# A change to a kernel

A Trainium2 kernel in raw Bass. Each change is traced through the code before it is run; then its result is given, and at the end why.

## The inputs

The reference program's inputs, by name, type and shape:

~~~text
L0_attn_x: float32 [4, 512, 128]
L0_attn_Wq: float32 [128, 128]
L0_attn_Wk: float32 [128, 128]
L0_attn_Wv: float32 [128, 128]
L0_attn_Wo: float32 [128, 128]
L0_ffn_router_w: float32 [128, 8]
L0_ffn_w1: float32 [8, 128, 128]
L0_ffn_w2: float32 [8, 128, 128]
L0_ffn_shared_gate_up: float32 [128, 256]
L0_ffn_shared_down: float32 [128, 128]
L0_ffn_shared_gate_w: float32 [128, 1]
~~~

## The kernel

This version passes the check below. Parts that the changes do not touch are left out, as marked.

~~~python
import concourse.bass as bass
from concourse import mybir
from contextlib import ExitStack
def macaron_block(nc: bass.Bass, x, w1, w2, gate_up, down, router, wq, wk, wv, wo,
                  q_const, k_const, least, causal, ident, ident_b, out):
    f32, f32r, bf16 = mybir.dt.float32, mybir.dt.float32r, mybir.dt.bfloat16
    i32 = mybir.dt.int32
    ALU, ACT, AX = mybir.AluOpType, mybir.ActivationFunctionType, mybir.AxisListType
    P = 128
    B, S, D = x.shape
    E, _, F = w1.shape
    NT = S // P
    H, HD = 16, D // 16
    NP = H // 2
    GH = 4
    NG = H // GH
    C = E + 1
    PARTS = 3
    PROD = 6 * HD
    ROWS_S, ROWS_T = PROD + 6, PROD + 9
    VW = 32
    RW = 10
    EPS = 1e-5
    SPAN = P * (NT * (NT + 1) // 2)
    WID = [S - P * kt for kt in range(NT)]
    ctx = ExitStack()
    with ctx:
        def sb(name, shape, dt=f32):
            return ctx.enter_context(nc.sbuf_tensor(name, shape, dt))
        def sem(name):
            return ctx.enter_context(nc.semaphore(name))
        NW = E * F + 2 * F + 3 * D
# ... lines 33 to 35 left out
        w2_sb = sb("w2_sb", [P, C, D])
        wo_sb = sb("wo_sb", [P, D])
        id_f, id_b = sb("id_f", [P, P]), sb("id_b", [P, P], bf16)
        least_lead = sb("least_lead", [P, E, E])
        causal_sb, masked_s = sb("causal_sb", [P, S]), sb("masked_s", [P, 4, S])
        X = sb("X", [P, B * NT, D])
        stats, mv, rstd = sb("stats", [P, NT, 6]), sb("mv", [P, NT, 2]), sb("rstd", [P, NT])
        vhalf, inverse_root = sb("vhalf", [P, NT]), sb("inverse_root", [P, NT])
        XN = sb("XN", [P, 2, NT, D])
        XH, XL = sb("XH", [P, 3, S], f32r), sb("XL", [P, 3, S], f32r)
# ... lines 46 to 57 left out
        QA = [sb(f"QA{i}", [P, NP, S], bf16) for i in range(2)]
        KA = [sb(f"KA{i}", [P, NP, S], bf16) for i in range(2)]
        VA = [sb(f"VA{i}", [P, NT, H, VW]) for i in range(2)]
        smax = sb("smax", [P, 2, GH, NT])
        smax_rest = sb("smax_rest", [P, GH, NT])
        smax3 = sb("smax3", [P, NT, GH, PARTS], bf16)
        smaxT = sb("smaxT", [GH * PARTS, 2, S], bf16)
        probs = [sb(f"probs{i}", [P, GH, SPAN]) for i in range(2)]
        OT = sb("OT", [P, S])
        rden = sb("rden", [P, NT, GH])
        AO = sb("AO", [P, NT, D])
        AT = sb("AT", [P, S])
        scratch = nc.dram_tensor("qk_scratch", [2, B, P, 6, S], bf16, kind="Internal").ap()
        banks = [ctx.enter_context(nc.psum_tensor(f"bank{i}", [P, S], f32)) for i in range(8)]
        Y_BANK, M0, M1 = banks[3:6], banks[6], banks[7]
        T_BANK, O_BANK, MISC = [banks[3], banks[4], banks[1]], banks[5], banks[6]
        ld_x = [sem(f"ld_x{b}") for b in range(B)]
        ld_w = [sem(f"ld_weights{k}") for k in range(5)]
        ld_mask, ld_c, ld_cf, ld_w2, ld_ac = sem("ld_mask"), sem("ld_c"), sem("ld_cf"), sem("ld_w2"), sem("ld_ac")
        w_high, w_split = sem("w_high"), sem("w_split")
        va_set = sem("va_set")
        mv_ready, root_ready = sem("mv_ready"), sem("root_ready")
        xn_ready, xt_ready, xh_ready, xl_ready = sem("xn_ready"), sem("xt_ready"), sem("xh_ready"), sem("xl_ready")
        lg_ready, shift_ready, ex_ready = sem("lg_ready"), sem("shift_ready"), sem("ex_ready")
        sm_ready, lead_ready, above_ready = sem("sm_ready"), sem("lead_ready"), sem("above_ready")
        coef_ready = sem("coef_ready")
        h_ready, act_ready, up_used = sem("h_ready"), sem("act_ready"), sem("up_used")
        y_ready, y_used = sem("y_ready"), sem("y_used")
        side_scaled, side_added, x_ffn3 = sem("side_scaled"), sem("side_added"), sem("x_ffn3")
        qk_ready, qk_high, qk_sub = sem("qk_ready"), sem("qk_high"), sem("qk_sub")
        mid_qk, parts_ready = sem("mid_qk"), sem("parts_ready")
        v_ready, v_sb = sem("v_ready"), sem("v_sb")
        scr_q, scr_k = sem("scr_q"), sem("scr_k")
        rows_ready = [[sem(f"rows_ready{i}_{g}") for g in range(NG)] for i in range(2)]
        aot_ready, at_sb, wo_ready, x_att = sem("aot_ready"), sem("at_sb"), sem("wo_ready"), sem("x_att")
        s_ready, s_used = sem("s_ready"), sem("s_used")
        nm3_ready, nmt_ready, nmt_sb = sem("nm3_ready"), sem("nmt_ready"), sem("nmt_sb")
        nm_rows = [sem("nm_rows0"), sem("nm_rows1")]
        t_ready, exp_done, masked = sem("t_ready"), sem("exp_done"), sem("masked")
        pv_ready, ot_sb, ott_ready, ott_used = sem("pv_ready"), sem("ot_sb"), sem("ott_ready"), sem("ott_used")
        stored = sem("stored")
        dve_chain, pool_chain = sem("dve_chain"), sem("pool_chain")
        block = ctx.enter_context(nc.Block())
        HID = E + 2
        LATER = (((0, 2), None), ((1, 0), (0, 3)), (None, (1, 1)), (None, (1, 2))), \
                (((2, 2), None), ((2, 3), None), (None, None), (None, None))
        XN_STEP = {2: 1}
        CUTS = ((0, 2 * F), (2 * F, 6 * F), (6 * F, (E + 2) * F), ((E + 2) * F, NW))
        NU = 10
        ORDER = ((0, 0), (0, 1), (0, 2), (1, 0), (0, 3), (1, 1), (1, 2), (1, 3), (2, 0), (2, 1), (2, 2), (2, 3))
        def ln_index(kind, b):
            return ORDER.index((kind, b))
        EARLY = 2 * NU
        EARLY_STEPS = {(2, 7): 1, (2, 8): 2, (3, 0): 2, (3, 1): 2, (3, 2): 1, (3, 3): 2, (3, 4): 2, (3, 5): 2,
                       (3, 6): 2, (3, 7): 2, (3, 8): 2}
        SIDE = tuple(C * (B - 1) + n for n in (1, 3, 5, 7))
        def y_count(i):
            return i - sum(s < i for s in SIDE)
        def score_bank(u):
            return banks[(2, 7)[u % 2]] if u < EARLY else banks[(2, 7, 0)[(u - EARLY) % 3]]
        def early_scores(j, n):
            first = sum(EARLY_STEPS[k] for k in EARLY_STEPS if k < (j, n))
            return [divmod(u, NU) for u in range(first, first + EARLY_STEPS.get((j, n), 0))]
        def h_slot(i):
            return i % (2 if B - 2 <= i // HID < B else 3)
        def h_previous(i):
            return max((k for k in range(max(0, i - 4), i) if h_slot(k) == h_slot(i)), default=None)
        def score_units(g):
            heads = [GH * g + k for k in (1, 0, 3, 2)]
            return ([[(0, h, 3)] for h in heads] + [[(3 * P, h, 0), (0, h, 2)] for h in heads]
                    + [[(0, h, 1), (2 * P, h + 2, 1)] for h in heads[:2]])
        def prob_units(g):
            heads = range(GH * g, GH * g + GH)
            return ([[(0, h, 0)] for h in heads] + [[(0, h, 3), (P, h, 1)] for h in heads]
                    + [[(0, h, 2), (2 * P, h + 2, 2)] for h in heads[:2]])
        POS = {0: 0, 3: 512, 1: 640, 2: 1024}
        NGT = B * NG
        STEPS = range(0, NGT + 1)
        QK_SCALE = (float(HD) ** -0.5, 1.0)
        XT_AT, VALUES_AT = {0: 2, 5: 3}, {4: 2, 8: 3}
        def projected_at(n, phase):
            return XT_AT.get(n + 1 - phase)
        OUT_SLOT = 7
        VALUE_SLOTS = ((0, 2), (1, 9))
        LAST_LN = 3
        XT_TAIL = ((NGT - 2, 4), (NGT - 1, 3))
        def batch_done(n):
            b, rest = divmod(n - 5, NG)
            return b if rest == 0 and 0 <= b < B else None
        @block.sync
        def _(sp):
            for t in (0, 1):
                sp.dma_start(X[:, t, :], x[0, t * P:(t + 1) * P, :]).then_inc(ld_x[0], 16)
            sp.dma_start(w_raw[:, 0:2 * F].rearrange("p (e f) -> p e f", f=F),
                         w1[0:2].rearrange("e d f -> d e f")).then_inc(ld_w[1], 16)
            sp.dma_start(w_raw[:, 2 * F:6 * F].rearrange("p (e f) -> p e f", f=F),
                         w1[2:6].rearrange("e d f -> d e f")).then_inc(ld_w[2], 16)
            sp.dma_start(w2_sb[:, 0:E, :], w2.rearrange("e f d -> f e d")).then_inc(ld_w2, 16)
            sp.dma_start(w_raw[:, 6 * F:E * F].rearrange("p (e f) -> p e f", f=F),
                         w1[6:E].rearrange("e d f -> d e f")).then_inc(ld_w[3], 16)
            sp.dma_start(w_raw[:, E * F:(E + 2) * F], gate_up).then_inc(ld_w[3], 16)
            sp.dma_start(w2_sb[:, E, :], down).then_inc(ld_w2, 16)
            for b in range(1, B):
                sp.dma_start(X[:, b * NT:(b + 1) * NT, :], x[b].rearrange("(t p) d -> p t d", p=P)).then_inc(ld_x[b], 16)
            for i, w in enumerate((wq, wk, wv)):
                sp.dma_start(w_raw[:, (E + 2) * F + i * D:(E + 2) * F + (i + 1) * D], w).then_inc(ld_w[4], 16)
            sp.dma_start(id_b[:, :], ident_b).then_inc(ld_ac, 16)
            sp.dma_start(wo_sb[:, :], wo).then_inc(ld_ac, 16)
            sp.dma_start(causal_sb[:, :], causal).then_inc(ld_mask, 16)
            for i in range(2):
                for par in range(2):
                    sp.dma_start(QA[i][64 * par + PROD:64 * par + PROD + 6, :, :], q_const[par]).then_inc(ld_ac, 16)
                    sp.dma_start(KA[i][64 * par + PROD:64 * par + PROD + 9, :, :], k_const[par]).then_inc(ld_ac, 16)
            def write_parts(b, i):
                sp.wait_ge(parts_ready, 2 * b + i + 1)
                part, dst = qk_parts[:, b % 2, i], scratch[i, b]
                if i == 0:
                    sp.dma_start(dst[:, 0:3, :], part[:, 0, :].unsqueeze(1).broadcast_to([P, 3, S])).then_inc(scr_q, 16)
                    sp.dma_start(dst[:, 3:5, :], part[:, 1, :].unsqueeze(1).broadcast_to([P, 2, S])).then_inc(scr_q, 16)
                    sp.dma_start(dst[:, 5, :], part[:, 2, :]).then_inc(scr_q, 16)
                else:
                    sp.dma_start(dst[:, 0:3, :], part[:, 0:3, :]).then_inc(scr_k, 16)
                    sp.dma_start(dst[:, 3:5, :], part[:, 0:2, :]).then_inc(scr_k, 16)
                    sp.dma_start(dst[:, 5, :], part[:, 0, :]).then_inc(scr_k, 16)
            def read_rows(G):
                b, g = divmod(G, NG)
                if b >= 2:
                    sp.wait_ge(t_ready, NU * (G - 2 * NG + 1))
                pairs = slice(GH // 2 * g, GH // 2 * (g + 1))
                for i, (scr, to) in enumerate(((scr_q, QA), (scr_k, KA))):
                    sp.wait_ge(scr, 48 * (b + 1))
                    rows = scratch[i, b].rearrange("(pair par d) s n -> par d s pair n", par=2, d=HD)
                    for par in range(2):
                        sp.dma_start(to[b % 2][64 * par:64 * par + PROD, pairs, :],
                                     rows[par][:, :, pairs, :].rearrange("d s pair n -> (d s) pair n")).then_inc(rows_ready[b % 2][g], 16)
            def maximum_rows(G):
                b, g = divmod(G, NG)
                sp.wait_ge(nmt_sb, G + 1)
                for hh in range(GH):
                    h = GH * g + hh
                    sp.dma_start(QA[b % 2][64 * (h % 2) + ROWS_S:64 * (h % 2) + ROWS_T, h // 2, :],
                                 smaxT[PARTS * hh:PARTS * (hh + 1), G % 2, :]).then_inc(nm_rows[G % 2], 16)
            write_parts(0, 0)
            write_parts(0, 1)
            for G in range(NG):
                read_rows(G)
            write_parts(1, 0)
            maximum_rows(0)
            write_parts(1, 1)
            for n in STEPS:
                if 0 <= n + 1 < NGT:
                    maximum_rows(n + 1)
                if n + NG < NGT:
                    read_rows(n + NG)
                if (b := projected_at(n, 2)) is not None:
                    write_parts(b, 0)
                if (b := projected_at(n, 3)) is not None:
                    write_parts(b, 1)
            for b in range(B):
                sp.wait_ge(y_used, y_count(C * (B + b + 1)))
                sp.dma_start(out[b].rearrange("(t p) d -> p t d", p=P), X[:, b * NT:(b + 1) * NT, :]).then_inc(stored, 16)
            sp.wait_ge(stored, 16 * B)
        @block.gpsimd
        def _(pool):
            count = [0]
            def link(ins):
                count[0] += 1
                ins.then_inc(pool_chain, 1)
                pool.wait_ge(pool_chain, count[0])
            def inverse_deviation():
                link(nc.gpsimd.tensor_scalar(vhalf[:, :], mv[:, :, 1], EPS, None, ALU.add))
                return nc.gpsimd.tensor_tensor(rstd[:, :], vhalf[:, :], inverse_root[:, :], ALU.pow)
            def layer_norm(n, b):
                pool.wait_ge(mv_ready, n + 1)
                link(inverse_deviation())
                if n >= 2:
                    pool.wait_ge(xt_ready, n - 1)
                link(nc.gpsimd.tensor_tensor(XN[:, n % 2], X[:, b * NT:(b + 1) * NT, :],
                                             mv[:, :, 0:1].broadcast_to([P, NT, D]), ALU.subtract))
                nc.gpsimd.tensor_tensor(XN[:, n % 2], XN[:, n % 2], rstd[:, :].unsqueeze(2).broadcast_to([P, NT, D]),
                                        ALU.mult).then_inc(xn_ready, 1)
            def route(j):
                pool.wait_ge(sm_ready, j + 1)
                other = ex[:, :, :].unsqueeze(2).broadcast_to([P, NT, E, E])
                own = ex[:, :, :].unsqueeze(3).broadcast_to([P, NT, E, E])
                nc.gpsimd.tensor_tensor(lead[:, :, :, :], other, own, ALU.subtract).then_inc(lead_ready, 1)
                pool.wait_ge(above_ready, j)
                half = E // 2
# ... lines 246 to 251 left out
                if j >= 2:
                    pool.wait_ge(y_used, y_count(C * (j - 1)))
                if j - 2 == B - 1:
                    pool.wait_ge(side_scaled, len(SIDE))
# ... lines 256 to 258 left out
            def add_side(k):
                pool.wait_ge(side_scaled, k + 1)
                if k >= 2:
                    pool.wait_ge(side_added, k - 1)
                nc.gpsimd.tensor_tensor(side[:, 0], side[:, 0], side[:, 1 + (k - 1) % 2], ALU.add).then_inc(side_added, 1)
            def finish_ffn3():
                pool.wait_ge(side_added, len(SIDE) - 1)
                pool.wait_ge(y_used, y_count(C * B))
                xt = X[:, (B - 1) * NT:B * NT, :]
                nc.gpsimd.tensor_tensor(xt, xt, side[:, 0], ALU.add).then_inc(x_ffn3, 1)
            def ffn(kind):
                for b in range(B):
                    before, after = LATER[kind][b]
                    if kind == 0 and b == 2:
                        low_qk(0, 0)
                        low_qk(0, 1)
                    if before:
                        layer_norm(ln_index(*before), before[1])
                    if kind == 0 and b == B - 1:
                        split_smax(0)
                        low_qk(1, 0)
                        add_side(1)
                        low_qk(1, 1)
                        add_side(2)
                    if b + 1 < B:
                        route(B * kind + b + 1)
                    if after:
                        layer_norm(ln_index(*after), after[1])
                    if kind == 0 and b == B - 1:
                        add_side(3)
                        split_smax(1)
                        finish_ffn3()
# ... lines 291 to 298 left out
            def low_qk(b, i):
                pool.wait_ge(mid_qk, 2 * b + i + 1)
                nc.gpsimd.tensor_tensor(qk_parts[:, b % 2, i, 2, :], qk_rest[:, i, :], qk_parts[:, b % 2, i, 1, :],
                                        ALU.subtract).then_inc(parts_ready, 1)
            def split_smax(G):
                pool.wait_ge(s_used, NU * (G + 1))
                if G >= 1:
                    pool.wait_ge(nmt_ready, G)
                m = smax[:, G % 2].rearrange("p h t -> p t h")
                r = smax_rest[:, :, :].rearrange("p h t -> p t h")
                link(nc.gpsimd.tensor_copy(smax3[:, :, :, 0], m))
                link(nc.gpsimd.tensor_tensor(r, m, smax3[:, :, :, 0], ALU.subtract))
                link(nc.gpsimd.tensor_copy(smax3[:, :, :, 1], r))
                nc.gpsimd.tensor_tensor(smax3[:, :, :, 2], r, smax3[:, :, :, 1], ALU.subtract).then_inc(nm3_ready, 1)
            def mask(G, tiles):
                for kt, need in tiles:
                    pool.wait_ge(exp_done, NU * G + need)
                    blk = probs[G % 2][:, :, POS[kt]:POS[kt] + P]
                    nc.gpsimd.affine_select(out=blk, in_=blk, compare_op=ALU.is_ge, fill=0.0, base=0,
                                            pattern=[[0, GH], [1, P]], channel_multiplier=-1).then_inc(masked, 1)
            ffn(0)
            for n in STEPS:
                if 0 <= n < NGT:
                    mask(n, ((0, 4), (3, 8), (1, 8)))
                for k in range(2):
                    if (b := projected_at(n, 2 + k)) is not None:
                        low_qk(b, k)
                if 0 <= n + 2 < NGT:
                    split_smax(n + 2)
                if 0 <= n < NGT:
                    mask(n, ((2, 10),))
                if n == LAST_LN:
                    layer_norm(ln_index(1, B - 1), B - 1)
                if n == NGT - 6:
                    layer_norm(ln_index(2, 0), 0)
                if n == NGT - 4:
                    layer_norm(ln_index(2, 1), 1)
            route(B)
            ffn(1)
        @block.scalar
        def _(ac):
            for t in (2, 3):
                ac.dma_start(X[:, t, :], x[0, t * P:(t + 1) * P, :]).then_inc(ld_x[0], 16)
            ac.dma_start(id_f[:, :], ident).then_inc(ld_c, 16)
            ac.dma_start(rt_raw[:, :], router).then_inc(ld_w[0], 16)
            ac.dma_start(least_lead[:, :, :], least.partition_broadcast(P)).then_inc(ld_cf, 16)
            def high_weights(k):
                ac.wait_ge(ld_w[k], 16 * (1, 1, 1, 2, 3)[k])
                if k == 0:
                    nc.scalar.activation(rt_parts[:, 0:RW], rt_raw[:, :], ACT.Copy).then_inc(w_high, 1)
                else:
                    c = slice(*CUTS[k - 1])
                    nc.scalar.activation(w_hi[:, c], w_raw[:, c], ACT.Copy).then_inc(w_high, 1)
            def split_xt(n):
                ac.wait_ge(xt_ready, n + 1)
                nc.scalar.activation(XH[:, n % 3, :], M0[:, :], ACT.Copy).then_inc(xh_ready, 1)
            def silu(i):
                j, n = divmod(i, C)
                ac.wait_ge(h_ready, HID * j + n + 1)
                if i >= 3:
                    ac.wait_ge(y_ready, i - 2)
                nc.scalar.activation(act[:, i % 3, :], banks[h_slot(HID * j + n)][:, :], ACT.Silu).then_inc(act_ready, 1)
            def router_silu(j):
                ac.wait_ge(shift_ready, j + 1)
                if j >= 1:
                    ac.wait_ge(coef_ready, j)
                nc.scalar.activation(th[:, :], lg[:, :, E],
                                     ACT.Tanh, scale=0.5).then_inc(ex_ready, 1)
                nc.scalar.activation(sl[:, :, :], shifted[:, :, :], ACT.Silu).then_inc(ex_ready, 1)
            def ffn(kind):
                for b in range(B):
                    j = B * kind + b
                    for n in range(C):
                        if j != B or n > 1:
                            silu(C * j + n)
                        if C * j + n - 1 in SIDE:
                            scale_side(SIDE.index(C * j + n - 1))
                        if b + 1 < B:
                            if n == XN_STEP.get(j, 0) + 1 and j != B:
                                split_xt(ln_index(2 * kind, b + 1))
                            if n == XN_STEP.get(j, 0) + 4:
                                router_silu(j + 1)
                        if j == B - 3 and n == 3:
                            high_weights(4)
                        if (j, n) in PROJECT_ACT:
                            part, *of = PROJECT_ACT[j, n]
                            part(*of)
                        if n == 3 and j == B:
                            copy_at(B - 1)
            def scale_side(k):
                i = SIDE[k]
                j, n = divmod(i, C)
                ac.wait_ge(y_ready, i + 1)
                if k == 0:
                    ac.wait_ge(coef_ready, j + 1)
                if k >= 3:
                    ac.wait_ge(side_added, k - 2)
                dst = side[:, 0 if k == 0 else 1 + (k - 1) % 2]
                for t in range(NT):
# ... lines 398 to 400 left out
            def high_qk(b, i):
                ac.wait_ge(qk_ready, 2 * b + i + 1)
                if b >= 2:
                    ac.wait_ge((scr_q, scr_k)[i], 48 * (b - 1))
                nc.scalar.activation(qk_parts[:, b % 2, i, 0, :], MISC[:, :], ACT.Copy, scale=QK_SCALE[i]).then_inc(qk_high, 1)
            def middle_qk(b, i):
                ac.wait_ge(qk_sub, 2 * b + i + 1)
                nc.scalar.activation(qk_parts[:, b % 2, i, 1, :], qk_rest[:, i, :], ACT.Copy).then_inc(mid_qk, 1)
            def values(b):
                ac.wait_ge(v_ready, b + 1)
                ac.wait_ge(va_set, 2)
                if b >= 2:
                    ac.wait_ge(pv_ready, NG * (b - 1))
                nc.scalar.activation(VA[b % 2][:, :, :, 0:HD],
                                     M0[:, :].rearrange("p (t h d) -> p t h d", t=NT, d=HD), ACT.Copy).then_inc(v_sb, 1)
            def exps(G, i):
                u = NU * G + i
                ac.wait_ge(t_ready, u + 1)
                if i == 0 and G >= 2:
                    ac.wait_ge(pv_ready, G - 1)
                a = prob_units(G % NG)[i]
                head = a[0][1] - GH * (G % NG)
# ... lines 423 to 430 left out
            def copy_smax(G):
                ac.wait_ge(nmt_ready, G + 1)
                if G >= 2:
                    ac.wait_ge(nm_rows[G % 2], 64 * (G // 2))
                nc.scalar.activation(smaxT[:, G % 2, :], MISC[0:GH * PARTS, 0:S // 2].bitcast(bf16), ACT.Copy).then_inc(nmt_sb, 1)
            def copy_out(G):
                ac.wait_ge(pv_ready, G + 1)
                if G >= 1:
                    ac.wait_ge(ott_ready, G)
                nc.scalar.activation(OT[:, :], O_BANK[:, :], ACT.Copy).then_inc(ot_sb, 1)
            def copy_at(b):
                ac.wait_ge(aot_ready, b + 1)
                if b >= 1:
                    ac.wait_ge(wo_ready, b)
                nc.scalar.activation(AT[:, :], M0[:, :], ACT.Copy).then_inc(at_sb, 1)
            PROJECT_ACT = {(1, 5): (split_xt, ln_index(1, 0)), (1, 7): (high_qk, 0, 0), (1, 8): (middle_qk, 0, 0),
                           (2, 0): (high_qk, 0, 1), (2, 1): (middle_qk, 0, 1),
                           (3, 3): (split_xt, ln_index(1, 1)), (3, 4): (high_qk, 1, 0), (3, 5): (middle_qk, 1, 0),
                           (3, 6): (copy_smax, 0), (3, 7): (high_qk, 1, 1), (3, 8): (middle_qk, 1, 1)}
            def load_table(k, function):
                nc.scalar.activation(table[:, k:k + 1], rt_raw[:, 0:1], function)
            ac.wait_ge(ld_w[0], 16)
            load_table(0, ACT.Silu)
            for k in range(2):
                high_weights(k)
            split_xt(0)
            for k in range(2, 4):
                high_weights(k)
            router_silu(0)
            ffn(0)
            load_table(1, ACT.Exp)
            for n in STEPS:
                for i in range(NU):
                    if 0 <= n < NGT:
                        exps(n, i)
                    if (n, i) in VALUE_SLOTS:
                        values(VALUE_SLOTS.index((n, i)))
                    if i == 3 and 0 <= n + 1 < NGT:
                        copy_smax(n + 1)
                    if (b := projected_at(n, 1)) is not None:
                        if i == 9:
                            split_xt(ln_index(1, b))
                    for k in range(2):
                        if (b := projected_at(n, 2 + k)) is not None:
# ... lines 475 to 492 left out
        def _(v):
            count = [0]
            def link(ins):
                count[0] += 1
                ins.then_inc(dve_chain, 1)
                v.wait_ge(dve_chain, count[0])
            def moments(kind, b):
                n = ln_index(kind, b)
                if n >= 1:
                    v.wait_ge(xn_ready, n)
                if kind == 0:
                    v.wait_ge(ld_x[b], 64 if b == 0 else 16)
                elif kind == 1:
                    v.wait_ge(y_used, y_count(C * (b + 1)))
                    if b == B - 1:
                        v.wait_ge(x_ffn3, 1)
                else:
                    v.wait_ge(x_att, b + 1)
                for t in range(NT):
                    i = nc.vector.bn_stats(stats[:, t, :], X[:, b * NT + t, :])
                link(i)
                for t in range(NT):
                    i = nc.vector.bn_aggr(mv[:, t, :], stats[:, t, :])
                i.then_inc(mv_ready, 1)
            def split_xt(n):
                v.wait_ge(xh_ready, n + 1)
                nc.vector.tensor_tensor(XL[:, n % 3, :], M0[:, :], XH[:, n % 3, :], ALU.subtract).then_inc(xl_ready, 1)
            halves = M1[:, 0:2 * RW * NT].rearrange("p (t a e) -> p t a e", a=2, e=RW)
            def router_shift(j):
                v.wait_ge(lg_ready, j + 1)
                if j >= 1:
                    v.wait_ge(ex_ready, 2 * j)
                link(nc.vector.tensor_copy(low[:, :, :], halves[:, :, 1, 0:C]))
                link(nc.vector.tensor_tensor(lg[:, :, :], halves[:, :, 0, 0:C], low[:, :, :], ALU.add))
                link(nc.vector.tensor_reduce(nmx[:, :], lg[:, :, 0:E], AX.X, ALU.max, negate=True))
                nc.vector.scalar_tensor_tensor(shifted[:, :, :], lg[:, :, 0:E], -1.0,
                                        nmx[:, :].unsqueeze(2).broadcast_to([P, NT, E]), ALU.add, ALU.add).then_inc(shift_ready, 1)
            def route_exp(j):
                v.wait_ge(ex_ready, 2 * (j + 1))
                if j >= 1:
                    v.wait_ge(coef_ready, j)
                link(nc.vector.tensor_tensor(rest[:, :, :], shifted[:, :, :], sl[:, :, :], ALU.subtract))
                link(nc.vector.reciprocal(rest[:, :, :], rest[:, :, :]))
                link(nc.vector.tensor_tensor(ex[:, :, :], sl[:, :, :], rest[:, :, :], ALU.mult))
                link(nc.vector.tensor_reduce(ssum[:, :], ex[:, :, :], AX.X, ALU.add))
                nc.vector.reciprocal(rsum[:, :], ssum[:, :]).then_inc(sm_ready, 1)
            def route_above(j):
                v.wait_ge(lead_ready, j)
                nc.vector.tensor_tensor(above[:, :, :, :], lead[:, :, :, :],
                                        least_lead[:, :, :].unsqueeze(1).broadcast_to([P, NT, E, E]),
                                        ALU.is_gt).then_inc(above_ready, 1)
            def first_route():
                other = ex[:, :, :].unsqueeze(2).broadcast_to([P, NT, E, E])
                own = ex[:, :, :].unsqueeze(3).broadcast_to([P, NT, E, E])
                link(nc.vector.tensor_tensor(lead[:, :, :, :], other, own, ALU.subtract))
                v.wait_ge(ld_cf, 16)
                link(nc.vector.tensor_tensor(above[:, :, :, :], lead[:, :, :, :],
# ... lines 550 to 553 left out
                nc.vector.tensor_scalar(coef[:, 0, :, E], th[:, :], 1.0, 0.25, ALU.add, ALU.mult)
                v.wait_ge(sm_ready, 1)
                nc.vector.tensor_tensor(coef[:, 0, :, 0:E], kept[:, :, :],
                                        rsum[:, :].unsqueeze(2).broadcast_to([P, NT, E]), ALU.mult).then_inc(coef_ready, 1)
            def gate_up(j):
                i = C * j + E
                v.wait_ge(act_ready, i + 1)
                v.wait_ge(h_ready, HID * (j + 1))
                if j >= 1:
                    v.wait_ge(y_ready, C * j)
                nc.vector.tensor_tensor(gated[:, :], act[:, i % 3, :], banks[h_slot(HID * j + E + 1)][:, :],
                                        ALU.mult).then_inc(up_used, 1)
            def accumulate(i):
                j, n = divmod(i, C)
                b = j % B
                v.wait_ge(y_ready, i + 1)
                if n == 0:
                    v.wait_ge(coef_ready, j + 1)
                    if j >= B:
                        v.wait_ge(x_att, b + 1)
                if i >= 1:
                    v.wait_ge(y_used, y_count(i))
                for t in range(NT):
                    m = nc.vector.scalar_tensor_tensor(X[:, b * NT + t, :], Y_BANK[i % 3][:, t * P:(t + 1) * P],
                                                       coef[:, j % 2, t, n:n + 1], X[:, b * NT + t, :], ALU.mult, ALU.add)
                m.then_inc(y_used, 1)
            def ffn(kind):
                for b in range(B):
                    j = B * kind + b
                    for n in range(C):
                        if n == C - 2:
                            gate_up(j)
                        if C * j + n not in SIDE:
                            accumulate(C * j + n)
                        if b + 1 < B:
                            late = XN_STEP.get(j, 0)
                            if n == late and j != B:
                                split_xt(ln_index(2 * kind, b + 1))
                            if n == late + 2:
                                router_shift(j + 1)
                            if n == late + 3:
                                route_exp(j + 1)
                            if n == min(late + 6, C - 1):
                                route_above(j + 1)
                        if n == 4 and j == B - 3:
                            low_weights(4)
                        if j == B and n == 0:
                            normalise(NGT - 1)
                        if j == B and n == 5:
                            add_attention(B - 1)
                        if (j, n) in PROJECT_DVE:
                            part, *of = PROJECT_DVE[j, n]
                            part(*of)
                        before, after = LATER[kind][b]
                        if before and n == 1:
                            moments(*before)
                        if after and n == 6:
                            moments(*after)
                        for G, i in early_scores(j, n):
                            maxima(G, i)
            def rest_qk(b, i):
                v.wait_ge(qk_high, 2 * b + i + 1)
                if b >= 1:
                    v.wait_ge(parts_ready, 2 * (b - 1) + i + 1)
                nc.vector.scalar_tensor_tensor(qk_rest[:, i, :], MISC[:, :], QK_SCALE[i], qk_parts[:, b % 2, i, 0, :],
                                               ALU.mult, ALU.subtract).then_inc(qk_sub, 1)
            def low_weights(k):
                v.wait_ge(w_high, k + 1)
                if k == 0:
                    nc.vector.tensor_tensor(rt_parts[:, RW:2 * RW], rt_raw[:, :], rt_parts[:, 0:RW], ALU.subtract).then_inc(w_split, 1)
                else:
                    c = slice(*CUTS[k - 1])
                    nc.vector.tensor_tensor(w_lo[:, c], w_raw[:, c], w_hi[:, c], ALU.subtract).then_inc(w_split, 1)
            def maxima(G, i):
                u = NU * G + i
# ... lines 629 to 642 left out
            def normalise(G):
                g = G % NG
                v.wait_ge(ott_ready, G + 1)
                o = MISC[:, :].rearrange("p (t h c) -> p t h c", t=NT, h=GH)
                link(nc.vector.reciprocal(rden[:, :, :], o[:, :, :, HD]))
                if g == 0 and G >= NG:
                    v.wait_ge(aot_ready, G // NG)
                dst = AO[:, :, GH * HD * g:GH * HD * (g + 1)].rearrange("p t (h d) -> p t h d", d=HD)
                i = nc.vector.tensor_tensor(dst, o[:, :, :, 0:HD], rden[:, :, :].unsqueeze(3).broadcast_to([P, NT, GH, HD]),
                                            ALU.mult)
                i.then_inc(ott_used, 1)
            def add_attention(b):
                v.wait_ge(wo_ready, b + 1)
                xt = X[:, b * NT:(b + 1) * NT, :]
                nc.vector.tensor_tensor(xt, xt, M0[:, :].rearrange("p (t d) -> p t d", t=NT), ALU.add).then_inc(x_att, 1)
            PROJECT_DVE = {(1, 4): (split_xt, ln_index(1, 0)), (1, 6): (rest_qk, 0, 0), (1, 8): (rest_qk, 0, 1),
                           (3, 2): (split_xt, ln_index(1, 1)), (3, 3): (rest_qk, 1, 0), (3, 7): (rest_qk, 1, 1)}
            moments(0, 0)
            v.wait_ge(root_ready, 1)
            for t in range(NT):
                i = nc.vector.tensor_scalar(XN[:, 0, t, :], X[:, t, :], mv[:, t, 0:1], rstd[:, t:t + 1],
                                            ALU.subtract, ALU.mult)
            i.then_inc(xn_ready, 1)
            low_weights(0)
            low_weights(1)
            split_xt(0)
            low_weights(2)
            moments(0, 1)
            router_shift(0)
            low_weights(3)
            route_exp(0)
            first_route()
            ffn(0)
            for n in STEPS:
                for i in range(NU):
                    if 0 <= n + 2 < NGT:
                        maxima(n + 2, i)
                    if i == OUT_SLOT and 0 <= n - 2 < NGT:
                        normalise(n - 2)
                    if n == LAST_LN and i == 6:
                        moments(1, B - 1)
                    if (b := projected_at(n, 1)) is not None:
                        if i == 9:
                            split_xt(ln_index(1, b))
                    for k in range(2):
                        if (b := projected_at(n, 2 + k)) is not None and i == 5:
# ... lines 689 to 701 left out
            ffn(1)
        @block.tensor
        def _(pe):
            def three_pass(dst, w_h, w_l, m_h, m_l):
                nc.tensor.matmul(dst, w_h, m_h, start=True, stop=False)
                nc.tensor.matmul(dst, w_h, m_l, start=False, stop=False)
                return nc.tensor.matmul(dst, w_l, m_h, start=False, stop=True)
            last_use = [None]
            def take_misc(used, value):
                if last_use[0]:
                    pe.wait_ge(*last_use[0])
                last_use[0] = (used, value)
            def transpose_xn(n, used, value):
                pe.wait_ge(xn_ready, n + 1)
                take_misc(used, value)
                for t in range(NT):
                    i = nc.tensor.transpose(M0[:, t * P:(t + 1) * P], XN[:, n % 2, t, :], id_f[:, :])
                i.then_inc(xt_ready, 1)
            def logits(j, n):
                pe.wait_ge(xl_ready, n + 1)
                if j >= 1:
                    pe.wait_ge(shift_ready, j)
                for t in range(NT):
                    c = slice(t * P, (t + 1) * P)
                    dst = M1[:, 2 * RW * t:2 * RW * (t + 1)]
                    nc.tensor.matmul(dst, XH[:, n % 3, c], rt_parts[:, :], start=True, stop=False)
                    i = nc.tensor.matmul(dst, XL[:, n % 3, c], rt_parts[:, :], start=False, stop=True)
                i.then_inc(lg_ready, 1)
            def hidden(j, n):
                i = HID * j + n
                ln = ln_index(2 * (j // B), j % B)
                if n == 0:
                    pe.wait_ge(xl_ready, ln + 1)
                if j == 0 and n in (0, 2, 6):
                    pe.wait_ge(w_split, {0: 2, 2: 3, 6: 4}[n])
                if (previous := h_previous(i)) is not None:
                    jj, nn = divmod(previous, HID)
                    if nn == E + 1:
                        pe.wait_ge(up_used, jj + 1)
                    else:
                        pe.wait_ge(act_ready, C * jj + nn + 1)
                c = slice(n * F, (n + 1) * F)
                three_pass(banks[h_slot(i)][:, :], w_hi[:, c], w_lo[:, c], XH[:, ln % 3, :], XL[:, ln % 3, :]).then_inc(h_ready, 1)
            def combine(j, n):
                i = C * j + n
                if n == E:
                    pe.wait_ge(up_used, j + 1)
                else:
                    pe.wait_ge(act_ready, i + 1)
                if i >= 3:
                    if i - 3 in SIDE:
                        pe.wait_ge(side_scaled, SIDE.index(i - 3) + 1)
                    else:
                        pe.wait_ge(y_used, y_count(i - 2))
                if j == 0 and n == 0:
                    pe.wait_ge(ld_w2, 32)
                if j == B and n == 2:
                    pe.wait_ge(ot_sb, NGT)
                for t in range(NT):
                    r = slice(t * P, (t + 1) * P)
                    a = gated[:, r] if n == E else act[:, i % 3, r]
                    m = nc.tensor.matmul(Y_BANK[i % 3][:, r], a, w2_sb[:, n, :], start=True, stop=True)
                m.then_inc(y_ready, 1)
            def ffn(kind):
                for b in range(B):
                    j, ln = B * kind + b, ln_index(2 * kind, b)
                    if j == 0:
                        hidden(j, 0)
                        hidden(j, 1)
                    for n in range(C):
                        if n + 2 < HID:
                            hidden(j, n + 2)
                        elif b + 1 < B:
                            hidden(j + 1, 0)
                            hidden(j + 1, 1)
                        combine(j, n)
                        if b + 1 < B:
                            nxt, late = ln_index(2 * kind, b + 1), XN_STEP.get(j, 0)
                            if n == late and j != B:
                                transpose_xn(nxt, xl_ready, nxt + 1)
                            if n == late + 2:
                                logits(j + 1, nxt)
                        if (j, n) in PROJECT_PE:
                            if (j, n) == (1, 6):
                                pe.wait_ge(w_split, 5)
                            part, *of = PROJECT_PE[j, n]
                            part(*of)
                        for G, k in early_scores(j, n):
                            score_pair(G - 2, k)
                        if j == B:
                            if n == 0:
                                transpose_out(NGT - 1)
                            if n == 2:
                                transpose_ao(B - 1)
                            if n == 4:
                                output(B - 1)
            def project(b, i):
                ln = ln_index(1, b)
                pe.wait_ge(xl_ready, ln + 1)
                take_misc(qk_sub, 2 * b + i + 1)
                c = slice((E + 2) * F + i * D, (E + 2) * F + (i + 1) * D)
                three_pass(MISC[:, :], w_hi[:, c], w_lo[:, c], XH[:, ln % 3, :], XL[:, ln % 3, :]).then_inc(qk_ready, 1)
            def values(b):
                ln = ln_index(1, b)
                c = slice((E + 2) * F + 2 * D, (E + 2) * F + 3 * D)
                take_misc(v_sb, b + 1)
                for t in range(NT):
                    r = slice(t * P, (t + 1) * P)
                    m = three_pass(MISC[:, r], XH[:, ln % 3, r], XL[:, ln % 3, r], w_hi[:, c], w_lo[:, c])
                m.then_inc(v_ready, 1)
# ... lines 812 to 835 left out
            def transpose_smax(G):
                pe.wait_ge(nm3_ready, G + 1)
                take_misc(nmt_sb, G + 1)
                dst = MISC[0:GH * PARTS, 0:S // 2].bitcast(bf16)
                for t in range(NT):
                    i = nc.tensor.transpose(dst[:, t * P:(t + 1) * P], smax3[:, t, :, :].rearrange("p h a -> p (h a)"), id_b[:, :])
                i.then_inc(nmt_ready, 1)
# ... lines 843 to 860 left out
            def score_pair(n, i):
                t = scores_t_steps(n, i) if 0 <= n < NGT else iter((0, 0))
                s = score_steps(n + 2, i) if 0 <= n + 2 < NGT else iter((0, 0))
                for _ in range(2):
                    next(t)
                    next(s)
            PIECES = ((0, 0, 256), (0, 256, 512), (3, 384, 512), (1, 128, 512), (2, 256, 512))
            PIECE_SLOTS = (2, 3, 5, 6, 8)
# ... lines 869 to 884 left out
            def transpose_out(G):
                pe.wait_ge(ot_sb, G + 1)
                take_misc(ott_used, G + 1)
                for t in range(NT):
                    i = nc.tensor.transpose(MISC[:, t * P:(t + 1) * P], OT[:, t * P:(t + 1) * P], id_f[:, :])
                i.then_inc(ott_ready, 1)
            def transpose_ao(b):
                pe.wait_ge(ott_used, NG * (b + 1))
                take_misc(at_sb, b + 1)
                for t in range(NT):
                    i = nc.tensor.transpose(MISC[:, t * P:(t + 1) * P], AO[:, t, :], id_f[:, :])
                i.then_inc(aot_ready, 1)
            def output(b):
                take_misc(x_att, b + 1)
                for t in range(NT):
                    m = nc.tensor.matmul(MISC[:, t * P:(t + 1) * P], AT[:, t * P:(t + 1) * P], wo_sb[:, :], start=True, stop=True)
                m.then_inc(wo_ready, 1)
            ln0, ln1 = ln_index(1, 0), ln_index(1, 1)
            PROJECT_PE = {(1, 4): (transpose_xn, ln0, xl_ready, ln0 + 1), (1, 6): (project, 0, 0), (1, 8): (project, 0, 1),
                          (3, 2): (transpose_xn, ln1, xl_ready, ln1 + 1), (3, 3): (project, 1, 0), (3, 5): (transpose_smax, 0),
                          (3, 6): (project, 1, 1)}
            pe.wait_ge(ld_c, 16)
            transpose_xn(0, xl_ready, 1)
            pe.wait_ge(w_split, 1)
            logits(0, 0)
            ffn(0)
            pe.wait_ge(up_used, B)
            for n in STEPS:
                for i in range(NU):
                    if n == 0 and i == 0:
                        pe.wait_ge(y_used, y_count(C * B))
                        pe.wait_ge(side_scaled, len(SIDE))
                    score_pair(n, i)
                    if (n, i) in VALUE_SLOTS:
                        values(VALUE_SLOTS.index((n, i)))
                    if i == 3 and 0 <= n + 1 < NGT:
                        transpose_smax(n + 1)
                    if i == OUT_SLOT and 0 <= n - 2 < NGT:
# ... lines 923 to 925 left out
                    if (b := projected_at(n, 1)) is not None:
                        if i == 9:
                            transpose_xn(ln_index(1, b), xl_ready, ln_index(1, b) + 1)
                    if (b := projected_at(n, 2)) is not None and i == 4:
                        project(b, 0)
# ... lines 931 to 948 left out
def kernel(**inputs):
# ... lines 950 to 955 left out
    H, S, E, P = 16, 512, 8, 128
    slopes = np.array([1.0 / ((2.0 ** 8) ** (1.0 / H)) ** (i + 1) for i in range(H)], np.float32)
    def parts(a):
        out, rest = [], np.asarray(a, np.float64)
        for _ in range(3):
            out.append(rest.astype(np.float32).astype(bf))
            rest = rest - out[-1].astype(np.float64)
        return out
# ... lines 964 to 984 left out
    for name, v in arrays.items():
        v = np.ascontiguousarray(v)
        data["in_" + name] = v
        args.append(nc.dram_tensor("in_" + name, v.shape, mybir.dt.from_np(v.dtype), kind="ExternalInput").ap())
    args.append(nc.dram_tensor("out_x", a["L0_attn_x"].shape, mybir.dt.float32, kind="ExternalOutput").ap())
# ... lines 990 to 993 left out
~~~

## The check

Each version is built for the chip and then run in the instruction-level simulator with its race detector on. The run must end, and the outputs must be finite and agree with the reference within bounds. A version can fail by a data race, a semaphore race, a deadlock, NaN or inf, wrong values, a read of memory that it has not written, or a refusal by the build. The simulator fills memory that was never written with NaN and refuses most reads of bytes that still belong to an earlier tile.

## Change 1, to the kernel above

~~~diff
--- before.py
+++ after.py
@@ -70,6 +70,7 @@
         scratch = nc.dram_tensor("qk_scratch", [2, B, P, 6, S], bf16, kind="Internal").ap()
         banks = [ctx.enter_context(nc.psum_tensor(f"bank{i}", [P, S], f32)) for i in range(8)]
         Y_BANK, M0, M1 = banks[3:6], banks[6], banks[7]
+        X0_BANK, Y_LAST = banks[5], banks[0]
         T_BANK, O_BANK, MISC = [banks[3], banks[4], banks[1]], banks[5], banks[6]
         ld_x = [sem(f"ld_x{b}") for b in range(B)]
         ld_w = [sem(f"ld_weights{k}") for k in range(5)]
@@ -78,6 +79,8 @@
         va_set = sem("va_set")
         mv_ready, root_ready = sem("mv_ready"), sem("root_ready")
         xn_ready, xt_ready, xh_ready, xl_ready = sem("xn_ready"), sem("xt_ready"), sem("xh_ready"), sem("xl_ready")
+        xn_half, xt_half, xh_half, xl_half = sem("xn_half"), sem("xt_half"), sem("xh_half"), sem("xl_half")
+        y_half, x_half = sem("y_half"), sem("x_half")
         lg_ready, shift_ready, ex_ready = sem("lg_ready"), sem("shift_ready"), sem("ex_ready")
         sm_ready, lead_ready, above_ready = sem("sm_ready"), sem("lead_ready"), sem("above_ready")
         coef_ready = sem("coef_ready")
@@ -99,6 +102,7 @@
         dve_chain, pool_chain = sem("dve_chain"), sem("pool_chain")
         block = ctx.enter_context(nc.Block())
         HID = E + 2
+        FIRST, SECOND = slice(0, S // 2), slice(S // 2, S)
         LATER = (((0, 2), None), ((1, 0), (0, 3)), (None, (1, 1)), (None, (1, 2))), \
                 (((2, 2), None), ((2, 3), None), (None, None), (None, None))
         XN_STEP = {2: 1}
@@ -213,10 +217,16 @@
                     write_parts(b, 0)
                 if (b := projected_at(n, 3)) is not None:
                     write_parts(b, 1)
-            for b in range(B):
+            for b in range(B - 1):
                 sp.wait_ge(y_used, y_count(C * (B + b + 1)))
                 sp.dma_start(out[b].rearrange("(t p) d -> p t d", p=P), X[:, b * NT:(b + 1) * NT, :]).then_inc(stored, 16)
-            sp.wait_ge(stored, 16 * B)
+            last = out[B - 1].rearrange("(t p) d -> p t d", p=P)
+            t0, th_, t1 = (B - 1) * NT, (B - 1) * NT + NT // 2, B * NT
+            sp.wait_ge(x_half, 1)
+            sp.dma_start(last[:, 0:NT // 2, :], X[:, t0:th_, :]).then_inc(stored, 16)
+            sp.wait_ge(y_used, y_count(2 * B * C))
+            sp.dma_start(last[:, NT // 2:NT, :], X[:, th_:t1, :]).then_inc(stored, 16)
+            sp.wait_ge(stored, 16 * (B + 1))
         @block.gpsimd
         def _(pool):
             count = [0]
@@ -323,10 +333,10 @@
                 for k in range(2):
                     if (b := projected_at(n, 2 + k)) is not None:
                         low_qk(b, k)
+                if 0 <= n < NGT:
+                    mask(n, ((2, 10),))
                 if 0 <= n + 2 < NGT:
                     split_smax(n + 2)
-                if 0 <= n < NGT:
-                    mask(n, ((2, 10),))
                 if n == LAST_LN:
                     layer_norm(ln_index(1, B - 1), B - 1)
                 if n == NGT - 6:
@@ -453,7 +463,10 @@
             load_table(0, ACT.Silu)
             for k in range(2):
                 high_weights(k)
-            split_xt(0)
+            ac.wait_ge(xt_half, 1)
+            nc.scalar.activation(XH[:, 0, FIRST], M0[:, FIRST], ACT.Copy).then_inc(xh_half, 1)
+            ac.wait_ge(xt_ready, 1)
+            nc.scalar.activation(XH[:, 0, SECOND], X0_BANK[:, SECOND], ACT.Copy).then_inc(xh_ready, 1)
             for k in range(2, 4):
                 high_weights(k)
             router_silu(0)
@@ -566,7 +579,10 @@
             def accumulate(i):
                 j, n = divmod(i, C)
                 b = j % B
-                v.wait_ge(y_ready, i + 1)
+                if i == 2 * B * C - 1:
+                    v.wait_ge(y_half, 1)
+                else:
+                    v.wait_ge(y_ready, i + 1)
                 if n == 0:
                     v.wait_ge(coef_ready, j + 1)
                     if j >= B:
@@ -574,8 +590,13 @@
                 if i >= 1:
                     v.wait_ge(y_used, y_count(i))
                 for t in range(NT):
-                    m = nc.vector.scalar_tensor_tensor(X[:, b * NT + t, :], Y_BANK[i % 3][:, t * P:(t + 1) * P],
+                    if i == 2 * B * C - 1 and t == NT // 2:
+                        v.wait_ge(y_ready, i + 1)
+                    bank = Y_LAST if i == 2 * B * C - 1 and t >= NT // 2 else Y_BANK[i % 3]
+                    m = nc.vector.scalar_tensor_tensor(X[:, b * NT + t, :], bank[:, t * P:(t + 1) * P],
                                                        coef[:, j % 2, t, n:n + 1], X[:, b * NT + t, :], ALU.mult, ALU.add)
+                    if i == 2 * B * C - 1 and t == NT // 2 - 1:
+                        m.then_inc(x_half, 1)
                 m.then_inc(y_used, 1)
             def ffn(kind):
                 for b in range(B):
@@ -662,10 +683,15 @@
             for t in range(NT):
                 i = nc.vector.tensor_scalar(XN[:, 0, t, :], X[:, t, :], mv[:, t, 0:1], rstd[:, t:t + 1],
                                             ALU.subtract, ALU.mult)
+                if t == NT // 2 - 1:
+                    i.then_inc(xn_half, 1)
             i.then_inc(xn_ready, 1)
             low_weights(0)
             low_weights(1)
-            split_xt(0)
+            v.wait_ge(xh_half, 1)
+            nc.vector.tensor_tensor(XL[:, 0, FIRST], M0[:, FIRST], XH[:, 0, FIRST], ALU.subtract).then_inc(xl_half, 1)
+            v.wait_ge(xh_ready, 1)
+            nc.vector.tensor_tensor(XL[:, 0, SECOND], X0_BANK[:, SECOND], XH[:, 0, SECOND], ALU.subtract).then_inc(xl_ready, 1)
             low_weights(2)
             moments(0, 1)
             router_shift(0)
@@ -718,10 +744,14 @@
                     i = nc.tensor.transpose(M0[:, t * P:(t + 1) * P], XN[:, n % 2, t, :], id_f[:, :])
                 i.then_inc(xt_ready, 1)
             def logits(j, n):
-                pe.wait_ge(xl_ready, n + 1)
-                if j >= 1:
+                if j == 0:
+                    pe.wait_ge(xl_half, 1)
+                else:
+                    pe.wait_ge(xl_ready, n + 1)
                     pe.wait_ge(shift_ready, j)
                 for t in range(NT):
+                    if j == 0 and t == NT // 2:
+                        pe.wait_ge(xl_ready, 1)
                     c = slice(t * P, (t + 1) * P)
                     dst = M1[:, 2 * RW * t:2 * RW * (t + 1)]
                     nc.tensor.matmul(dst, XH[:, n % 3, c], rt_parts[:, :], start=True, stop=False)
@@ -760,7 +790,10 @@
                 for t in range(NT):
                     r = slice(t * P, (t + 1) * P)
                     a = gated[:, r] if n == E else act[:, i % 3, r]
-                    m = nc.tensor.matmul(Y_BANK[i % 3][:, r], a, w2_sb[:, n, :], start=True, stop=True)
+                    bank = Y_LAST if i == 2 * B * C - 1 and t >= NT // 2 else Y_BANK[i % 3]
+                    m = nc.tensor.matmul(bank[:, r], a, w2_sb[:, n, :], start=True, stop=True)
+                    if i == 2 * B * C - 1 and t == NT // 2 - 1:
+                        m.then_inc(y_half, 1)
                 m.then_inc(y_ready, 1)
             def ffn(kind):
                 for b in range(B):
@@ -904,7 +937,15 @@
                           (3, 2): (transpose_xn, ln1, xl_ready, ln1 + 1), (3, 3): (project, 1, 0), (3, 5): (transpose_smax, 0),
                           (3, 6): (project, 1, 1)}
             pe.wait_ge(ld_c, 16)
-            transpose_xn(0, xl_ready, 1)
+            pe.wait_ge(xn_half, 1)
+            take_misc(xl_ready, 1)
+            for t in range(NT):
+                if t == NT // 2:
+                    pe.wait_ge(xn_ready, 1)
+                i = nc.tensor.transpose((M0 if t < NT // 2 else X0_BANK)[:, t * P:(t + 1) * P], XN[:, 0, t, :], id_f[:, :])
+                if t == NT // 2 - 1:
+                    i.then_inc(xt_half, 1)
+            i.then_inc(xt_ready, 1)
             pe.wait_ge(w_split, 1)
             logits(0, 0)
             ffn(0)
~~~

### Trace

Constants: B=4 (`ORDER` runs b to 3), S=512, NT=4, E=8, C=9, HID=10, NGT=16, NU=10. The last product is i = 2·4·9−1 = 71 (j=7, n=8).

1. Hunks.
- Aliases `X0_BANK` = banks[5], `Y_LAST` = banks[0].
- Six new semaphores `*_half`; slices `FIRST` 0:256, `SECOND` 256:512.
- SP: the last store is split in two; final wait `stored` ≥ 80.
- Pool: `mask(n, ((2, 10),))` moves before `split_smax(n + 2)`.
- ACT: `split_xt(0)` becomes two copies, from M0 and from banks[5].
- DVE `accumulate(71)`: waits `y_half`, then `y_ready`; tiles 2,3 read banks[0]; raises `x_half`.
- DVE prologue: `xn_half`; `split_xt(0)` becomes two subtractions.
- PE `logits(0)`: waits `xl_half`, then `xl_ready`.
- PE `combine(7, 8)`: tiles 2,3 go to banks[0]; raises `y_half`.
- PE prologue: the first transpose is split over banks 6 and 5.

2. Prologue data flow. DVE writes XN tiles 0,1 and raises `xn_half` on tile 1. PE waits for it, transposes t=0,1 into banks[6][:, 0:256], waits `xn_ready` ≥ 1, and transposes t=2,3 into banks[5][:, 256:512]. These are exactly the columns that `M0[:, FIRST]` and `X0_BANK[:, SECOND]` read. Is tile 0 of XN complete at `xn_half`? The Trainium skill, "PSUM — Partial Sum Buffer", gives the VectorE queue as strict FIFO and says matmuls complete in program order. The increment sits on the producing instruction itself, so the earlier tile is covered, and likewise for `xt_half`. All operands are fp32 PSUM sources or SBUF tiles of the same types as in `split_xt`.

3. Bank conflicts in the prologue. The same page warns that two engines on one bank and quadrant collide, reads included.
- Bank 6: PE writes, `xt_half`, ACT reads, `xh_half`, DVE reads. Serial.
- Bank 5: PE writes, `xt_ready`, ACT reads, `xh_ready`, DVE reads, `xl_ready`. Serial.
- The overlaps (PE on 5 with ACT or DVE on 6; ACT on 5 with DVE on 6) fall on different banks.
- Next PE write to bank 6 is `transpose_xn(1)`, whose `take_misc` waits `xl_ready` ≥ 1. That increment is on the SECOND subtraction, queued behind the FIRST one on DVE.
- Next PE write to bank 5 is `combine(0, 2)` (`Y_BANK[2]`), behind `pe.wait_ge(xl_ready, ln + 1)` in `hidden(0, 0)`.

4. Counts. `xn_ready`, `xt_ready`, `xh_ready`, `xl_ready` each still get one increment for index 0, so later thresholds are unchanged. Each half semaphore has one increment and one waiter at 1. `logits(0)`: t=0,1 read XH/XL columns 0:256 after `xl_half`, which implies `xh_half`; t=2,3 read 256:512 after `xl_ready` ≥ 1. For j ≥ 1 both old waits remain. A cycle? DVE runs `low_weights(0)`, `(1)` (needs ACT's `high_weights`, which depend on loads only), then waits `xh_half` ← `xt_half` ← `xn_half`, raised earlier on DVE. PE's `w_split` ≥ 1 wait comes after the transposes. The chain is acyclic.

5. `Y_LAST` = banks[0] against the hidden products. For j=7, `i // HID` = 7 lies outside [2,4), so slots are i % 3: hidden 75→0, 76→1, 77→2, 78→0, 79→1. Bank 0 is last written by hidden 78 (n=8) and read by `silu(71)`, which raises `act_ready` to 72. `combine(7, 8)` has n == E and waits only `up_used` ≥ 8. Is the silu read of bank 0 finished? `gate_up(7)` has i=71 and begins `v.wait_ge(act_ready, i + 1)` = 72 before the instruction that raises `up_used` to 8. The read is therefore complete before PE overwrites columns 256:512. `gate_up(7)` itself reads `banks[h_slot(79)]` = bank 1. After hidden 79 no hidden follows, since `b + 1 < B` is false for b=3. Scores in bank 0 were consumed during the attention steps, before hidden 78.

6. Last product. `Y_BANK[71 % 3]` = banks[5]. PE waits `y_used` ≥ y_count(69) = 65, which is accumulate(68), the previous reader of bank 5. Tiles 0,1 go to bank 5, `y_half` is raised, tiles 2,3 go to bank 0 with `start=True, stop=True`, `y_ready` reaches 72. DVE reads bank 5 columns 0:256 after `y_half` while PE writes bank 0, and reads bank 0 only after `y_ready` ≥ 72. The wait `y_used` ≥ y_count(71) = 67 still precedes the first update of X, ordering it after accumulate(70). The four instructions of the loop touch different X tiles.

7. Stores. SIDE = (28,30,32,34), so y_count(72) = 68 = 72 − 4 increments of `y_used`; the old wait for b=3 was y_count(9·8), the same value. First half: DMA reads X[:, 12:14] after `x_half`, raised on the t=1 update; t=0 precedes it on the FIFO queue. DVE then writes X[:, 14] and X[:, 15], byte ranges disjoint from the DMA source. Second half reads X[:, 14:16] after `y_used` ≥ 68. DRAM targets `last[:, 0:2]` and `last[:, 2:4]` are disjoint. Five DMAs × 16 = 80 = 16·(B+1), and the only wait is on the full total, so a partial count cannot satisfy it.

8. Pool reorder, deadlock. The mask of tile 2 waits `exp_done` ≥ 10n+10 and now stands before `split_smax(n + 2)`. Does `exps(n, 9)` need `nm3_ready` n+3? That value is consumed by `transpose_smax(n + 2)`, issued at step n+1, i=3. Within step n, PE needs `transpose_smax(n + 1)`, fed by the pool's step n−1 (for n=0, `split_smax(1)` in `ffn(0)`). ACT's `copy_smax(n + 1)` has the same source. So at n=0, 7 and 13 `exps(n, 9)` depends only on earlier pool work; at n=14,15 no split exists and the order is as before. `low_qk` stays ahead of both. Conversely `split_smax` waits `s_used` ≥ 10(n+3) and `nmt_ready` ≥ n+2, and the mask now comes before those waits, which only releases its consumers earlier.

9. Pool reorder, races. Which orders are lost? `masked` 4n+4 formerly implied that `split_smax(n + 2)` had passed its waits and read `smax`. The increments on `masked` keep their sequence (tiles 0,3,1,2). The next writer of `smax[:, G % 2]` is `maxima(G + 2)` on DVE, and its guard is in lines left out, as are the waits of `score_steps` and `weigh_values`. From the printed lines: `split_smax(G)` runs in step G−2, `maxima(G + 2)` in step G. DVE's `normalise(n - 2)` at step G−1 waits `ott_ready`, raised by PE at slot 7 of that step, behind `transpose_smax(G)` at slot 3, which waits `nm3_ready` ≥ G+1. The call of `transpose_out` is in omitted lines under `i == OUT_SLOT`; it applies for G ≥ 3, and for G=2 step 1 has no normalise, so that case rests on the unseen guard. The mask and the split touch `probs` and `smax*`, disjoint buffers; `layer_norm` now follows the split's last instruction and shares no buffer with it.

10. Weighing. No fault follows from the printed lines. The riskiest new access is the PE write to banks[0] in `combine(7, 8)`, closed by `v.wait_ge(act_ready, i + 1)` in `gate_up` through `up_used`. The remaining doubt is the unseen guard on `smax` after the pool reorder. The version is expected to pass.

Verdict before the run: it passes the check (chance of passing: 85 in 100).

### Result

The version passed the check. It also gave the right result on a Trainium2 chip.

## Why change 1 passed

A near version failed with a data race:

~~~text
PsumBankConflict: PSUM bank conflict (core 0): Activation READ(bank6) and the earlier PE WRITE(bank6) both use PSUM bank 6, partitions 0-31, and nothing orders them: the earlier instruction is PE instruction #4 and engine Activation is only synchronized with PE instructions through #2.
Prior Instruction I-3130 :  PE Matmult out=[dt.float32@bank6_set+384:[[512, 128], [1, 128]]] in=[dt.float32@id_f_set:[[128, 128], [1, 128]], dt.float32@XN_set+384:[[1024, 128], [1, 128]]] start_tensor_calc=True stop_tensor_calc=True is_transpose=True tile_size=(128, 128) tile_position=(0, 0)  update:S[xt_ready]++1
[cut]
~~~

From that version to this one (the hunks that bear on the fault; 2 others are left out):

~~~diff
--- before.py
+++ after.py
@@ -71,4 +71,5 @@
         banks = [ctx.enter_context(nc.psum_tensor(f"bank{i}", [P, S], f32)) for i in range(8)]
         Y_BANK, M0, M1 = banks[3:6], banks[6], banks[7]
+        X0_BANK, Y_LAST = banks[5], banks[0]
         T_BANK, O_BANK, MISC = [banks[3], banks[4], banks[1]], banks[5], banks[6]
         ld_x = [sem(f"ld_x{b}") for b in range(B)]
@@ -466,5 +467,5 @@
             nc.scalar.activation(XH[:, 0, FIRST], M0[:, FIRST], ACT.Copy).then_inc(xh_half, 1)
             ac.wait_ge(xt_ready, 1)
-            nc.scalar.activation(XH[:, 0, SECOND], M0[:, SECOND], ACT.Copy).then_inc(xh_ready, 1)
+            nc.scalar.activation(XH[:, 0, SECOND], X0_BANK[:, SECOND], ACT.Copy).then_inc(xh_ready, 1)
             for k in range(2, 4):
                 high_weights(k)
@@ -690,5 +692,5 @@
             nc.vector.tensor_tensor(XL[:, 0, FIRST], M0[:, FIRST], XH[:, 0, FIRST], ALU.subtract).then_inc(xl_half, 1)
             v.wait_ge(xh_ready, 1)
-            nc.vector.tensor_tensor(XL[:, 0, SECOND], M0[:, SECOND], XH[:, 0, SECOND], ALU.subtract).then_inc(xl_ready, 1)
+            nc.vector.tensor_tensor(XL[:, 0, SECOND], X0_BANK[:, SECOND], XH[:, 0, SECOND], ALU.subtract).then_inc(xl_ready, 1)
             low_weights(2)
             moments(0, 1)
@@ -940,5 +943,5 @@
                 if t == NT // 2:
                     pe.wait_ge(xn_ready, 1)
-                i = nc.tensor.transpose(M0[:, t * P:(t + 1) * P], XN[:, 0, t, :], id_f[:, :])
+                i = nc.tensor.transpose((M0 if t < NT // 2 else X0_BANK)[:, t * P:(t + 1) * P], XN[:, 0, t, :], id_f[:, :])
                 if t == NT // 2 - 1:
                     i.then_inc(xt_half, 1)
~~~

The riskiest place is the split of the first transpose. ACT's copy `XH[:, 0, FIRST], M0[:, FIRST]` waits only for `xt_half`, raised after tile 1, while PE still has tiles 2 and 3 to write. In the near version those tiles also went to `M0`. The message names that pair: ACT's read of bank 6 is synchronized with PE "through #2", while PE instruction #4 (I-3130, `bank6_set+384`, raising `xt_ready`) writes bank 6. The columns are disjoint, 0:256 against 384:512, which does not help. The rule comes from the Trainium skill, "PSUM — Partial Sum Buffer": two engines on one bank and quadrant collide even at different addresses. The message agrees.

The closing line is `(M0 if t < NT // 2 else X0_BANK)`: tiles 2 and 3 land in banks[5], and both `SECOND` readers follow them. The original kernel waited `xt_ready` for all four tiles.

Bank 5 is next written by `combine(0, 2)`, behind `pe.wait_ge(xl_ready, ln + 1)` in `hidden(0, 0)`. `Y_LAST` gives product 71 the same separation: DVE reads bank 5 after `y_half` while PE writes bank 0, which `gate_up` frees through `v.wait_ge(act_ready, i + 1)` and `up_used`. Without `Y_LAST` the same conflict is likely on bank 5 (not run in isolation).

The trace in hindsight. No step's conclusion is found false. One wording is too strong: step 5 says `combine(7, 8)` waits only `up_used` ≥ 8, but it also waits `y_used` ≥ 65, as step 6 states; that second wait does not order the silu read of bank 0, so the argument stands. Step 3 decided it: it placed the overlapping accesses on banks 5 and 6, the separation the near version lacked. Steps 5 and 6 closed the same risk for product 71. Step 10 ranked the write to banks[0] riskiest, whereas the near version's message falls on the bank 6 prologue.

Step 9 rested on left-out lines (the guard in `maxima`, the call of `transpose_out`). Step 8 rested partly on the unseen waits of the score steps, and step 5's remark on scores in bank 0 did too. The run with the race detector settles the doubt about `smax` after the pool reorder and shows no deadlock.

To carry over. When a PSUM producer is split so that a reader on another engine starts on a half-way semaphore, check that the writes still to come go to a different bank, since disjoint columns of one bank and quadrant still conflict. Then check that the borrowed bank's previous reader and next writer are ordered by a wait.
